# A change to a kernel

A Trainium2 kernel in raw Bass. Each change is traced through the code before it is run; then its result is given, and at the end why.

## The inputs

The reference program's inputs, by name, type and shape:

~~~text
x: float32 [4, 512, 256]
ctx_1024: float32 [4, 64, 256]
L0_attn_q_weight: float32 [256, 16, 16]
L0_attn_v_weight: float32 [256, 16, 16]
L0_attn_out_w: float32 [256, 256]
L0_attn_out_b: float32 [256]
L0_xattn_Wq: float32 [256, 1024]
L0_xattn_bq: float32 [1024]
L0_xattn_Wk: float32 [256, 1024]
L0_xattn_bk: float32 [1024]
L0_xattn_Wv: float32 [256, 1024]
L0_xattn_bv: float32 [1024]
L0_xattn_Wo: float32 [1024, 256]
L0_xattn_bo: float32 [256]
L0_ffn_Ws: float32 [256, 8]
L0_ffn_bs: float32 [8]
L0_ffn_W1: float32 [8, 256, 1024]
L0_ffn_b1: float32 [8, 1024]
L0_ffn_W2: float32 [8, 1024, 256]
L0_ffn_b2: float32 [8, 256]
~~~

## The kernel

This version passes the check below. Parts that the changes do not touch are left out, as marked.

~~~python
def build_program(nc, A, out):
    import concourse.bass as bass
    from concourse import mybir
    from concourse.alu_op_type import AluOpType as ALU
    from contextlib import ExitStack
    import numpy as np
    F32, F32R, BF16 = mybir.dt.float32, mybir.dt.float32r, mybir.dt.bfloat16
    I32, U32 = mybir.dt.int32, mybir.dt.uint32
    ACT = mybir.ActivationFunctionType
    AX = mybir.AxisListType
    P = 128
    T, B, D = A["x"].shape
    ROWS = T * B
    NT = ROWS // P
    NJ = B // P
    MC = D // P
    HS = A["L0_attn_q_weight"].shape[1]
    HD = D // HS
    CB, CK, _ = A["ctx_1024"].shape
# ... lines 20 to 23 left out
    E = A["L0_ffn_Ws"].shape[1]
    CAP = ROWS // E
    F = A["L0_ffn_W1"].shape[2]
    FC = F // P
    NH = CAP // P
# ... lines 29 to 31 left out
    SEARCHES = NBITS // 2
# ... lines 33 to 35 left out
    NV = 5
# ... lines 37 to 46 left out
    class At:
# ... lines 48 to 52 left out
        def within(self, count):
            return not isinstance(self.n, int) or 0 <= self.n < count
        @property
        def slot(self):
# ... lines 57 to 63 left out
    def wait(eng, sem, value):
        if isinstance(value, int) and value <= 0:
            return
        eng.wait_ge(sem, value)
    class Order:
        def __init__(self, eng, sem):
            self.eng, self.sem, self.base, self.k = eng, sem, 0, 0
        def __call__(self, ins):
            self.k += 1
            ins.then_inc(self.sem, 1)
            self.eng.wait_ge(self.sem, self.base + self.k)
# ... lines 75 to 81 left out
    with ctx:
        sem = lambda name: ctx.enter_context(nc.semaphore(name))
        def region(tensors, stack=None):
            got = [(stack or ctx).enter_context(nc.sbuf_tensor(n, s, d)) for n, s, d in tensors]
            return got if len(got) > 1 else got[0]
# ... lines 87 to 97 left out
        blk_ones, blk_tri = region([("blk_ones", [P, P], BF16), ("blk_tri", [P, P], BF16)])
        one_col = region([("one_col", [P, 2], F32)])
        neg_half = region([("neg_half", [P, NT], F32)])
        eps_col, warm = region([("eps_col", [P, 1], F32), ("warm", [P, 1], F32)])
        bias_cols, b1_cols = region([("bias_cols", [P, 3 * NC], F32), ("b1_cols", [P, E * FC], F32)])
        bo_bc, ws_sb, bs_bc = region([("bo_bc", [P, D], F32), ("ws_sb", [P, MC, E], F32), ("bs_bc", [P, E], F32)])
        stats, mv, rstd = region([("stats", [P, NT, 6], F32), ("mv", [P, NT, 2], F32), ("rstd", [P, NT], F32)])
        nmean = region([("nmean", [P, NT], F32)])
        stats3, mv3, rstd3 = region([("stats3", [P, 2, 6], F32), ("mv3", [P, 2, 2], F32), ("rstd3", [P, 2], F32)])
        mx, sums, rsum = region([("mx", [P, 2, HX], F32), ("sums", [P, 2, HX], F32), ("rsum", [P, 2, HX], F32)])
        gates, idx = region([("gates", [P, E, NH], F32), ("idx", [P, E, NH], U32)])
# ... lines 109 to 116 stand in the diff
        nmean3, neg_one = region([("nmean3", [P, 2], F32), ("neg_one", [P, 1], F32)])
        kT = region([("kT", [P, 2, CB * CK], F32)])
        (X,), (onehot, iota_rep, xg) = overlay(
            [("X", [P, NT, D], F32)],
            [("onehot", [P, 2, P, NT], BF16), ("iota_rep", [P, P, NT], BF16), ("xg", [P, 2, NH, D], F32)])
        (V_T,), (h_hi, h_lo) = overlay(
            [("V_T", [P, NC, CB, CK], F32)],
            [("h_hi", [P, FC, CAP], F32R), ("h_lo", [P, FC, CAP], F32R)])
# ... lines 125 to 144 left out
        (WqT, mixT, _, ctxT, Wv, Wo), late, ffn = overlay(
            [("WqT", [P, NC, D], F32), ("mixT", [P, MC, T, P], F32), ("room", [P, 2 * D], F32),
             ("ctxT", [P, MC, CB * CK], F32), ("Wv", [P, MC, HK], F32),
             ("Wo", [P, NC, D], F32)],
            [("prob", [P, 2, HX, CK], F32), ("xn2", [P, 2, D], F32), ("xT_hi", [P, 2, MC, P], F32R),
             ("xT_lo", [P, 2, MC, P], F32R), ("xn3", [P, 2, D], F32),
             ("PT_hi", [P, 2, NC, P], F32R), ("PT_lo", [P, 2, NC, P], F32R)],
# ... lines 152 to 165 stand in the diff
        banks += [q_banks[:, 2 * m:2 * m + 2].rearrange("p a n -> p (a n)") for m in range(2)]
        banks += [bank(i) for i in range(4, 8)]
        ex = banks[7][:, 0:(NP + 1) * HS].rearrange("p (a h) -> p a h", h=HS)
        den = banks[7][:, 128:128 + T * HS].rearrange("p (a h) -> p a h", h=HS)
        rden = banks[7][:, 256:256 + T * HS].rearrange("p (a h) -> p a h", h=HS)
        ld_x = [sem(f"ld_x{j}") for j in range(NJ)]
        ld = {n: sem(f"ld_{n}") for n in ("cols", "ctx", "wqa", "attw", "outb", "small", "wq", "wk", "wv")}
        xn3_stored = sem("xn3_stored")
        x2_stored = sem("x2_stored")
        ident_ready, mask_ready, consts_ready, ones_ready = (
            sem(n) for n in ("ident_ready", "mask_ready", "consts_ready", "ones_ready"))
        pool_order, dve_order, powers = sem("pool_order"), sem("dve_order"), sem("powers")
        full = [sem(f"full{b}") for b in range(8)]
        cols_ready, ctxT_ready, owT_ready, MT_ready, Nw_ready = (
            sem(n) for n in ("cols_ready", "ctxT_ready", "owT_ready", "MT_ready", "Nw_ready"))
        WqT_ready, bq_placed, kv_ready = (
            sem(n) for n in ("WqT_ready", "bq_placed", "kv_ready"))
        G_hi_ready, G_ready = (sem(n) for n in ("G_hi_ready", "G_ready"))
        V_ready = sem("V_ready")
        H_hi_ready, H_ready = sem("H_hi_ready"), sem("H_ready")
        var1_ready, rstd1_ready, xn1_ready, xnT_ready, q_ready = (
            sem(n) for n in ("var1_ready", "rstd1_ready", "xn1_ready", "xnT_ready", "q_ready"))
        dif_ready, sq_ready, dist_ready, ex_ready, weighted, summed, scaled, mixed, mixT_ready = (
            sem(n) for n in ("dif_ready", "sq_ready", "dist_ready", "ex_ready", "weighted", "summed", "scaled",
                             "mixed", "mixT_ready"))
        xb_ready, x1_ready, var2_ready, rstd2_ready = (
            sem(n) for n in ("xb_ready", "x1_ready", "var2_ready", "rstd2_ready"))
# ... lines 193 to 202 left out
        def block_turns(what, j):
            bank, by = {"T": (0, xnT_ready), "M": (0, mixT_ready), "q": (2, dif_ready), "y": (0, x1_ready)}[what]
# ... lines 205 to 239 left out
        v3 = lambda ap, a: ap.rearrange("p (a n) -> p a n", a=a)
        raw = lambda ap: ap.bitcast(F32)
# ... lines 242 to 248 left out
        def sp_part1(sp):
            def load_x(j):
                sp.dma_start(X[:, j::NJ, :], x_rows[:, j::NJ, :]).then_inc(ld_x[j], 16)
            load_x(0)
            sp.dma_start(wqa[:], wq_s).then_inc(ld["wqa"], 16)
            load_x(1)
            sp.dma_start(ctx_sb, ctx_rows).then_inc(ld["ctx"], 16)
            sp.dma_start(owa, ow_s).then_inc(ld["attw"], 16)
            sp.dma_start(wva, wv_s).then_inc(ld["attw"], 16)
            load_x(2)
            sp.dma_start(Wq[:], chunked(A["L0_xattn_Wq"])).then_inc(ld["wq"], 16)
            load_x(3)
            sp.dma_start(Wk[:], chunked(A["L0_xattn_Wk"])).then_inc(ld["wk"], 16)
            sp.dma_start(Wv[:], chunked(A["L0_xattn_Wv"])).then_inc(ld["wv"], 16)
            sp.dma_start(Wo[:], chunked(A["L0_xattn_Wo"])).then_inc(xn3_stored, 16)
# ... lines 264 to 279 left out
        def pool_more_tables(pool, order):
# ... lines 281 to 291 left out
            for r in range(SEARCHES):
                ins = g.memset(trials_f[:, r, 1:2], float(4 ** (SEARCHES - 1 - r)))
# ... lines 294 to 303 left out
            g.tensor_scalar(blk_half[:], blk_ones[:], 0.5, None, ALU.mult).then_inc(consts_ready, 1)
        def pool_part1(pool, order):
            g = nc.gpsimd
            power = Order(pool, powers)
            def inverse_std(tiles, var_ready, n, done):
# ... lines 309 to 313 left out
                g.tensor_scalar(nmean[:, tiles], nmean[:, tiles], -1.0, None, ALU.mult).then_inc(done, 1)
# ... lines 315 to 321 left out
            for s in range(NJ):
                if s >= 1:
                    pool.wait_ge(scaled, s)
                    g.tensor_tensor(acc[:], acc[:], q[:, (s - 1) % 2], ALU.add).then_inc(mixed, 1)
                pool.wait_ge(xn1_ready, T * (s + 1))
                g.tensor_tensor(X[:, s::NJ, :], X[:, s::NJ, :],
                                outb_bc[:].unsqueeze(1).to_broadcast([P, T, D]), ALU.add).then_inc(xb_ready, 1)
# ... lines 329 to 333 left out
            g.tensor_tensor(acc[:], acc[:], q[:, (NJ - 1) % 2], ALU.add).then_inc(mixed, 1)
# ... lines 335 to 341 left out
        def act_part1(act):
# ... lines 343 to 351 left out
            def xnT_evac(j):
                for m in range(MC):
                    ps = bank_full(act, f"T{j}{m}")
                    a.activation(xnT[:, m], v3(ps[:], T), ACT.Copy).then_inc(xnT_ready, 1)
            def q_evac(j, *halves):
                if j >= 2:
                    act.wait_ge(mixed, j - 1)
                for m in halves or range(2):
                    ps = bank_full(act, f"q{j}{m}")
                    a.activation(q[:, j % 2, 2 * m:2 * m + 2], v3(ps[:], 2), ACT.Copy).then_inc(q_ready, 1)
# ... lines 362 to 387 left out
            def mixT_evac(j):
                for m in range(MC):
                    ps = bank_full(act, f"M{j}{m}")
                    a.activation(mixT[:, m], v3(ps[:], T), ACT.Copy).then_inc(mixT_ready, 1)
            def G_evac(c):
                for h in range(2):
                    ps = bank_full(act, f"G{c}{h}")
                    a.activation(of_head(G_hi, c, h), by_chunk(ps), ACT.Copy, scale=DK ** -0.5).then_inc(G_hi_ready, 1)
# ... lines 396 to 408 left out
            a.activation(ctxT[:], v3(ps[:], MC), ACT.Copy).then_inc(ctxT_ready, 1)
# ... lines 410 to 414 left out
            a.activation(owT[:], v3(ps[:], MC), ACT.Copy).then_inc(owT_ready, 1)
            ps = bank_full(act, "cols")
            a.activation(bias_cols[:], ps[:, 0:3 * NC], ACT.Copy).then_inc(cols_ready, 1)
# ... lines 418 to 456 left out
        def dve_part1(dve, order):
            v = nc.vector
            def statistics(j, var_ready):
                for t in range(T):
                    ins = v.bn_stats(stats[:, t * NJ + j, :], X[:, t * NJ + j, :])
                order(ins)
                for t in range(T):
                    ins = v.bn_aggr(mv[:, t * NJ + j, :], stats[:, t * NJ + j, :])
# ... lines 465 to 472 left out
            def WqT_evac(k):
                ps = v3(bank_full(dve, f"WqT{k}")[:], 2)
                for c in range(2):
                    ins = v.tensor_scalar(WqT[:, 2 * k + c, 0:D - 1], ps[:, c, 0:D - 1], ps[:, c, D - 1:D], None,
# ... lines 477 to 499 left out
            def distances(s):
# ... lines 501 to 503 left out
                v.tensor_reduce(dist[:].rearrange("p a h -> p (a h)"),
                                sq[:].rearrange("p a (h d) -> p (a h) d", d=HD), AX.X, ALU.add).then_inc(dist_ready, 1)
            def weigh(s):
                dve.wait_ge(ex_ready, s + 1)
                for t, first, step in ((0, 0, 1), (1, 4, 1), (2, 1, 2), (3, 2, 1)):
                    ins = v.tensor_reduce(den[:, t], ex[:, first:first + 2 * step + 1:step].rearrange("p a h -> p h a"),
# ... lines 510 to 515 left out
                v.tensor_tensor(by_head(w), by_head(w),
                                ex[:, 0:NP].rearrange("p a h -> p (a h)").unsqueeze(2).to_broadcast([P, NP * HS, HD]),
                                ALU.mult).then_inc(weighted, 1)
# ... lines 519 to 521 left out
            for t in range(1, T):
                i = t * NJ
                v.tensor_scalar(xn1[:, t], X[:, i], mv[:, i, 0:1], rstd[:, i:i + 1], ALU.subtract,
                                ALU.mult).then_inc(xn1_ready, 1)
# ... lines 526 to 534 left out
            v.tensor_tensor(MTs[:], v3(ps[:, 0:MC * P], MC), mask16[:].unsqueeze(1).to_broadcast([P, MC, P]),
                            ALU.mult).then_inc(MT_ready, 1)
# ... lines 537 to 574 left out
            v.memset(masks[:, 1:2], (1 << LOW_BITS) - 1).then_inc(ones_ready, 1)
# ... lines 576 to 710 left out
        LEAD_T, LEAD, LAG = 3, 2, 1
        steps = lambda a, b: [At(0, k, NJ) for k in range(a, b)]
        DONE = LAG + 1
# ... lines 714 to 723 left out
        def pe_H(pe):
            t = nc.tensor
            def H_chunk(c):
                if c == 0:
                    pe.wait_ge(xn3_stored, 16)
# ... lines 729 to 737 left out
        def act_H(act):
            a = nc.scalar
            def H_chunk(c):
                for m in range(2):
                    ps = bank_full(act, f"H{c}{m}")
                    a.activation(H_hi[:, 2 * m:2 * m + 2, c], v3(ps[:], 2), ACT.Copy).then_inc(H_hi_ready, 1)
            return H_chunk
        def dve_H(dve):
            def H_chunk(c):
                for m in range(2):
                    ps = bank_full(dve, f"H{c}{m}")
                    dve.wait_ge(H_hi_ready, 2 * c + m + 1)
                    nc.vector.tensor_tensor(H_lo[:, 2 * m:2 * m + 2, c], v3(ps[:], 2), raw(H_hi[:, 2 * m:2 * m + 2, c]),
                                            ALU.subtract).then_inc(H_ready, 1)
            return H_chunk
        xn2_ready, T_full, xT_hi_ready, xT_ready = (sem(n) for n in ("xn2_ready", "T_full", "xT_hi_ready", "xT_ready"))
        scores_full, max_ready, shifted, exp_ready, rsum_ready, prob_ready = (
            sem(n) for n in ("scores_full", "max_ready", "shifted", "exp_ready", "rsum_ready", "prob_ready"))
        PT_full, PT_hi_ready, PT_ready = sem("PT_full"), sem("PT_hi_ready"), sem("PT_ready")
# ... lines 757 to 762 stand in the diff
            t.matmul(out_ps, hi, rhs_lo, start=False, stop=False)
            return t.matmul(out_ps, lo, rhs_hi, start=False, stop=last_one)
        def pe_step(pe, k):
            t = nc.tensor
            nxt, new, cur, done = k + LEAD_T, k + LEAD, k, k + (-DONE)
# ... lines 768 to 770 left out
            if cur.within(NT):
                s, n = cur.slot, cur.n
                pe.wait_ge(prob_ready, n + 1)
                wait(pe, PT_ready, 2 * n)
# ... lines 775 to 782 left out
            if nxt.within(NT):
                s, n = nxt.slot, nxt.n
                pe.wait_ge(xn2_ready, n + 1)
                wait(pe, xT_ready, n)
                for m in range(MC):
# ... lines 788 to 794 stand in the diff
                    mm = t.transpose(banks[6][:, D + m * P:D + (m + 1) * P], xn3[:, s, m * P:(m + 1) * P], ident[:])
            mm.then_inc(T_full, 1)
            if new.within(NT):
                s, n, b = new.slot, new.n, new.group
                pe.wait_ge(xT_ready, n + 1)
                wait(pe, shifted, n - 1)
                if n < 2:
                    pe.wait_ge(H_ready, max(H_last[2 * s:2 * s + 2]))
                for g in range(2):
                    cols = slice(g * 512, (g + 1) * 512)
# ... lines 805 to 808 left out
            if cur.within(NT):
                s, n, b = cur.slot, cur.n, cur.group
                wait(pe, x2_ready, n)
# ... lines 812 to 830 left out
        def act_step(act, k, H_chunk):
            a = nc.scalar
            ahead, nxt, new, cur, old, done = k + LEAD_T + 1, k + LEAD_T, k + LEAD, k, k + (-LAG), k + (-DONE)
            if cur.within(NT):
                s, n = cur.slot, cur.n
                for g in range(2):
                    act.wait_ge(PT_full, 2 * n + g + 1)
                    a.activation(PT_hi[:, s, 4 * g:4 * g + 4], v3(banks[4 + g][:], 4), ACT.Copy).then_inc(PT_hi_ready, 1)
            if done.within(NT):
                s, n = done.slot, done.n
                act.wait_ge(T_full, n + DONE + LEAD_T + 1)
                a.activation(xn3T[:, s], v3(banks[6][:, D:2 * D], MC), ACT.Copy).then_inc(xn3T_ready, 1)
            if nxt.within(NT):
                s, n = nxt.slot, nxt.n
                act.wait_ge(T_full, n + 1)
                wait(act, scores_full, n - 1)
                a.activation(xT_hi[:, s], v3(banks[6][:, 0:D], MC), ACT.Copy).then_inc(xT_hi_ready, 1)
            if ahead.within(NT) and ahead.n >= len(H_STEPS):
                s, n = ahead.slot, ahead.n
                act.wait_ge(T_full, n - 1)
                a.activation(xn2[:, s, 0:D - 1], X[:, n, 0:D - 1], ACT.Identity, bias=nmean[:, n:n + 1],
# ... lines 852 to 858 stand in the diff
                a.activation(xn3[:, s], X[:, n, :], ACT.Identity, bias=nmean3[:, s:s + 1],
                             scale=rstd3[:, s:s + 1]).then_inc(xn3_ready, 1)
            if new.within(NT):
                s, n = new.slot, new.n
                if k in H_STEPS and k.n in H_BEFORE_EXP:
                    H_chunk(H_BEFORE_EXP[k.n])
                act.wait_ge(shifted, n + 1)
                a.activation(prob[:, s], prob[:, s], ACT.Exp).then_inc(exp_ready, 1)
        def pool_step(pool, k, order):
            g = nc.gpsimd
            nxt, old, normed = k + LEAD_T, k + (-LAG), k + 1
            if old.within(NT):
# ... lines 871 to 880 stand in the diff
                g.tensor_tensor(prob[:, s], prob[:, s], rsum[:, s].unsqueeze(2).to_broadcast([P, HX, CK]),
                                ALU.mult).then_inc(prob_ready, 1)
            if nxt.within(NT):
                n = nxt.n
                pool.wait_ge(xn2_ready, n + 1)
                g.tensor_tensor(X[:, n, :], X[:, n, :], bo_bc[:], ALU.add).then_inc(x1b_ready, 1)
# ... lines 887 to 889 left out
        W1_loaded, W2_loaded = ([sem(f"{w}_loaded{p}") for p in range(PLACES)] for w in ("W1", "W2"))
        W1_hi_ready, W2_hi_ready, W1_ready, W2_ready, W1_late, W2_late = (
            sem(n) for n in ("W1_hi_ready", "W2_hi_ready", "W1_ready", "W2_ready", "W1_late", "W2_late"))
# ... lines 893 to 904 left out
        def W_high(act, nth):
            e, j, part = half(nth)
            p = e % PLACES
            if j < 2:
                act.wait_ge(scores_full, NJ * (e + 1))
                act.wait_ge(W1_loaded[p], 16)
                nc.scalar.activation(W1_hi[:, part, p], W1_raw[:, part, p], ACT.Copy).then_inc(W1_hi_ready, 1)
            else:
                act.wait_ge(out_full, NJ * (e + 1))
                act.wait_ge(W2_loaded[p], 16)
                nc.scalar.activation(W2_hi[:, p, part], W2_raw[:, p, part], ACT.Copy).then_inc(W2_hi_ready, 1)
        def W_low(pool, nth):
            e, j, part = half(nth)
# ... lines 918 to 922 left out
            nc.gpsimd.tensor_tensor(lo[at], W[at], raw(hi[at]), ALU.subtract).then_inc(ready, 1)
        def dve_step(dve, k, order):
            v = nc.vector
            nxt, new, cur, old, normed = k + LEAD_T, k + LEAD, k, k + (-LAG), k + 1
            if old.within(NT):
# ... lines 928 to 930 left out
                v.tensor_tensor(X[:, n, :], banks[7][:, 0:D], X[:, n, :], ALU.add).then_inc(x2_ready, 1)
                dve.wait_ge(x2_ready, n + 1)
            def PT_low():
                for g in range(2):
                    dve.wait_ge(PT_hi_ready, 2 * cur.n + g + 1)
                    c = slice(4 * g, 4 * g + 4)
                    v.tensor_tensor(PT_lo[:, cur.slot, c], v3(banks[4 + g][:], 4), raw(PT_hi[:, cur.slot, c]),
                                    ALU.subtract).then_inc(PT_ready, 1)
            if not new.within(NT):
# ... lines 940 to 945 stand in the diff
                    dve.wait_ge(exp_ready, normed.n + 1)
                    order(v.tensor_reduce(sums[:, normed.slot], prob[:, normed.slot], AX.X, ALU.add))
                    v.reciprocal(rsum[:, normed.slot], sums[:, normed.slot]).then_inc(rsum_ready, 1)
            else:
                if normed.within(NT):
                    dve.wait_ge(exp_ready, normed.n + 1)
                    last = v.tensor_reduce(sums[:, normed.slot], prob[:, normed.slot], AX.X, ALU.add)
                if old.within(NT):
                    last = v.bn_stats(stats3[:, s], X[:, n, :])
                if old.within(NT) or normed.within(NT):
                    order(last)
                if normed.within(NT):
                    v.reciprocal(rsum[:, normed.slot], sums[:, normed.slot]).then_inc(rsum_ready, 1)
                if old.within(NT):
                    v.bn_aggr(mv3[:, s], stats3[:, s]).then_inc(var3_ready, 1)
                if cur.within(NT):
                    PT_low()
            if nxt.within(NT):
                s, n = nxt.slot, nxt.n
                dve.wait_ge(xT_hi_ready, n + 1)
                v.tensor_tensor(xT_lo[:, s], v3(banks[6][:, 0:D], MC), raw(xT_hi[:, s]), ALU.subtract).then_inc(xT_ready, 1)
            if new.within(NT):
                s, n = new.slot, new.n
                dve.wait_ge(scores_full, n + 1)
                wait(dve, PT_full, 2 * (n - 1))
                for g in range(2):
                    hs = slice(8 * g, 8 * g + 8)
                    ps = v3(sc(s)[g][:], 8)
                    v.tensor_reduce(mx[:, s, hs], ps, AX.X, ALU.max).then_inc(max_ready, 1)
                for g in range(2):
                    hs = slice(8 * g, 8 * g + 8)
                    ps = v3(sc(s)[g][:], 8)
                    dve.wait_ge(max_ready, 2 * n + g + 1)
                    ins = v.tensor_tensor(prob[:, s, hs], ps, mx[:, s, hs].unsqueeze(2).to_broadcast([P, 8, CK]),
                                          ALU.subtract)
# ... lines 981 to 987 stand in the diff
                    sp.wait_ge(x2_ready, n + 1)
                    sp.dma_start(out_rows[:, n - NJ + 1:n + 1, :], X[:, n - NJ + 1:n + 1, :]).then_inc(x2_stored, 16)
                    sp.wait_ge(out_full, n + 1)
                    load_W2(sp, n // NJ)
                if n % NJ == 1:
                    sp.wait_ge(scores_full, NJ * (n // NJ + 1))
                    load_W1(sp, n // NJ)
# ... lines 995 to 998 left out
        def act_part2(act):
            H_of = act_H(act)
            def H_chunk(c):
                for nth, chunks in enumerate(H_BEFORE_ACT):
                    if c == chunks[0]:
                        act.wait_ge(rstd2_ready, nth + 1)
                        wait(act, T_full, nth - 1)
# ... lines 1006 to 1016 left out
        tried_ready, signs_ready = sem("tried_ready"), sem("signs_ready")
        shifted3, exp3_ready, probs_ready, keysT_full, count_full, count_ready = (
            sem(n) for n in ("shifted3", "exp3_ready", "probs_ready", "keysT_full", "count_full",
                             "count_ready"))
        ranks_ready, offsets_full, pos_ready, posT_full, vals_split = (
            sem(n) for n in ("ranks_ready", "offsets_full", "pos_ready", "posT_full", "vals_split"))
        iota_ready = sem("iota_ready")
        flat3 = lambda ap: ap.rearrange("p a b -> p (a b)")
# ... lines 1025 to 1034 left out
        def dve_part3(dve, order):
            v = nc.vector
            dve.wait_ge(logits_full, DONE)
            order(v.tensor_tensor(logits[:], v3(banks[7][:, D:D + NT * E], NT),
                                  bs_bc[:].unsqueeze(1).to_broadcast([P, NT, E]), ALU.add))
            order(v.tensor_reduce(rowmax[:], logits[:], AX.X, ALU.max))
            v.tensor_tensor(logits[:], logits[:], rowmax[:].unsqueeze(2).to_broadcast([P, NT, E]),
                            ALU.subtract).then_inc(shifted3, 1)
            dve.wait_ge(exp3_ready, 1)
            order(v.tensor_reduce(rowmax[:], logits[:], AX.X, ALU.add))
# ... lines 1045 to 1054 stand in the diff
            dve.wait_ge(tried_ready, 1)
            tried, searched = trials_f[:, 0], high[:]
            for r in range(SEARCHES):
                for b in range(1, 3):
                    ins = v.tensor_scalar(flags_all[:, b - 1], searched, tried[:, b:b + 1], None, ALU.is_ge, ALU.add,
                                          accum_out=cnt[:, b - 1:b])
                ins.then_inc(count_ready, 1)
                new = r + 1 in (HIGH_ROUNDS, SEARCHES)
                if r == 0:
                    v.tensor_tensor(bits[:, 1], patterns, masks[:, 1:2].to_broadcast([P, P]), ALU.bitwise_and)
# ... lines 1065 to 1074 left out
                if not new:
                    v.scalar_tensor_tensor(out=trial[:], in0=steps_f[:, r], scalar=reached[:], in1=known,
                                           op0=ALU.mult, op1=ALU.add).then_inc(tried_ready, 1)
                    dve.wait_ge(tried_ready, r + 2)
                    tried = trial
                else:
                    order(v.scalar_tensor_tensor(out=thr[:], in0=step, scalar=reached[:], in1=tried[:, 0:1],
                                                 op0=ALU.mult, op1=ALU.add))
                if r + 1 == HIGH_ROUNDS:
                    v.scalar_tensor_tensor(out=keys[:], in0=high[:], scalar=thr[:], in1=low[:],
                                           op0=ALU.subtract, op1=ALU.add).then_inc(tried_ready, 1)
                    dve.wait_ge(tried_ready, r + 2)
# ... lines 1087 to 1116 stand in the diff
            v.tensor_scalar(halves[0][:, a:b], second[:, a:b], 0.5, None, ALU.is_lt)
            order(v.tensor_scalar(halves[1][:, a:b], second[:, a:b], 0.5, None, ALU.is_ge))
            for h in range(NH):
                v.tensor_tensor(vals_h[:, a:b, :, h], vals[:, a:b],
                                halves[h][:, a:b].unsqueeze(3).to_broadcast([P, b - a, NT, NV]), ALU.mult)
        def act_part3(act):
            act.wait_ge(shifted3, 1)
            nc.scalar.activation(logits[:], logits[:], ACT.Exp).then_inc(exp3_ready, 1)
# ... lines 1125 to 1136 left out
        def pool_part3(pool, order):
# ... lines 1138 to 1150 left out
            order(g.tensor_tensor(rest[:], rest[:], vals[:, :, :, 3], ALU.subtract))
            g.tensor_copy(vals[:, :, :, 4], rest[:]).then_inc(vals_split, 1)
        def pe_part3(pe):
            t = nc.tensor
            pe.wait_ge(probs_ready, 1)
            t.transpose(banks[0][:, 0:P], flat3(probs[:]), ident[:]).then_inc(keysT_full, 1)
            for r in range(SEARCHES):
                pe.wait_ge(count_ready, r + 1)
                t.matmul(banks[1][:, 0:3], blk_ones[:], cnt[:], start=True, stop=False)
# ... lines 1160 to 1178 stand in the diff
            sp.wait_ge(logits_full, DONE)
            sp.wait_ge(xn3_stored, 16 * NT + 16)
            sp.dma_start(b2_bc[:], row_broadcast(A["L0_ffn_b2"].rearrange("e d -> (e d)"), E * D)
                         .rearrange("p (e d) -> p e d", e=E)).then_inc(b2_loaded, 16)
            for e in range(PLACES, E):
                sp.wait_ge(up_full, (FC // 2) * (e - PLACES + 1))
                load_W1(sp, e)
                sp.wait_ge(down_full, NH * (e - PLACES + 1))
                load_W2(sp, e)
# ... lines 1188 to 1206 stand in the diff
                list_of(x)
            transposes(EXPERTS[0])
            list_of(FIRST_LISTS[-1])
            for k in EXPERTS:
# ... lines 1211 to 1217 stand in the diff
                        bank = banks[f // 2]
                        if f % 2 == 0:
                            wait(pe, h_ready, (FC // 2) * (e - 1) + f // 2 + 1)
# ... lines 1221 to 1226 stand in the diff
                            mm.then_inc(up_full, 1)
                if nxt.within(E):
                    transposes(nxt)
                for h in range(NH):
                    if cur.within(E):
                        e, s = cur.n, cur.slot
                        if h == 0:
                            wait_W2(pe, e)
                        wait(pe, y_ready, NH * (e - 1) + h + 1)
                        for f in range(FC):
                            if h == 0 and f % 2 == 0:
                                pe.wait_ge(h_ready, (FC // 2) * e + f // 2 + 1)
                            hs = slice(h * P, (h + 1) * P)
                            mm = product3(banks[6 + h][:, 0:D], h_hi[:, f, hs], h_lo[:, f, hs], W2_hi[:, p, f], W2_lo[:, p, f],
                                          f == 0, f == FC - 1)
                            if ahead.within(E) and h == NH - 1 and f == FC // 2 - 1:
                                list_of(ahead)
                        mm.then_inc(down_full, 1)
        def act_part4(act):
            a = nc.scalar
            def xgT_high(x):
# ... lines 1248 to 1254 stand in the diff
                if cur.within(E):
                    e = cur.n
                    for g in range(FC // 2):
                        n = (FC // 2) * e + g
                        act.wait_ge(up_full, n + 1)
                        wait(act, h_ready, n - 1)
                        for f in (2 * g, 2 * g + 1):
                            ins = a.activation(hbuf[:, g % 2, f % 2], banks[g][:, (f % 2) * CAP:(f % 2 + 1) * CAP],
                                               ACT.Gelu_apprx_tanh, bias=b1_cols[:, e * FC + f:e * FC + f + 1])
                        ins.then_inc(gelu_ready, 1)
                if nxt.within(E):
                    xgT_high(nxt)
                if cur.within(E) and PLACES <= (k + 3).n < E:
# ... lines 1268 to 1270 left out
                    for m in range(MC):
                        a.activation(W1_hi[:, m, p], W1_raw[:, m, p], ACT.Copy).then_inc(W1_hi_ready, 1)
                    act.wait_ge(W2_loaded[p], 32)
                    for part in (slice(0, FC // 2), slice(FC // 2, FC)):
                        a.activation(W2_hi[:, p, part], W2_raw[:, p, part], ACT.Copy).then_inc(W2_hi_ready, 1)
        def pool_part4(pool, order):
            g = nc.gpsimd
            def gather(x):
                e, s = x.n, x.slot
                pool.wait_ge(idx_ready, e + 1)
                wait(pool, xgT_full, e - 1)
# ... lines 1282 to 1288 stand in the diff
            for k in EXPERTS:
                nxt2, cur = k + 2, k
                if nxt2.within(E):
                    gather(nxt2)
                if cur.within(E):
# ... lines 1294 to 1296 left out
                    for h in range(NH):
                        pool.wait_ge(y_ready, NH * e + h + 1)
                        if h == 0:
                            wait(pool, added, 16 * NH * e)
                        g.indirect_dma_start(out_flat, bass.IndirectOffsetOnAxis(ap=idx[:, e, h:h + 1], axis=0),
                                             ybuf[:, h], None, bounds_check=ROWS - 1, oob_is_err=True,
                                             compute_op=ALU.add).then_inc(added, 16)
            pool.wait_ge(added, 16 * NH * E)
        def dve_part4(dve, order):
            v = nc.vector
            dve.wait_ge(iota_ready, 1)
            def outputs(e):
                dve.wait_ge(b2_loaded, 16)
                wait(dve, added, 16 * NH * e)
                for h in range(NH):
                    ins = v.tensor_scalar(ybuf[:, h], b2_bc[:, e], gates[:, e, h:h + 1], None, ALU.mult)
                ins.then_inc(yb_ready, 1)
                dve.wait_ge(yb_ready, e + 1)
                for h in range(NH):
                    dve.wait_ge(down_full, NH * e + h + 1)
                    v.scalar_tensor_tensor(out=ybuf[:, h], in0=banks[6 + h][:, 0:D], scalar=gates[:, e, h:h + 1],
                                           in1=ybuf[:, h], op0=ALU.mult, op1=ALU.add).then_inc(y_ready, 1)
            LOW_AT = [[(1, 3)], [(2, 3)], [(1, 4), (2, 4)], [(1, 5)], [(2, 5), (1, 6)], [(2, 6), (1, 7)], [(2, 7)], []]
            def W_low_late(layer, e):
                p = e % PLACES
                W, hi, lo, hi_ready, late = ((W1_raw, W1_hi, W1_lo, W1_hi_ready, W1_late) if layer == 1 else
                                             (W2_raw, W2_hi, W2_lo, W2_hi_ready, W2_late))
                dve.wait_ge(hi_ready, 2 * (e + 1))
                at = (slice(None), slice(None), p) if layer == 1 else (slice(None), p)
# ... lines 1326 to 1333 stand in the diff
                order(v.tensor_copy(list_sb[:, s], v3(banks[5][:, 0:NH * NV], NH)))
                v.scalar_tensor_tensor(out=idx[:, e], in0=list_sb[:, s, :, 0], scalar=float(P), in1=list_sb[:, s, :, 1],
                                       op0=ALU.mult, op1=ALU.add).then_inc(idx_ready, 1)
# ... lines 1337 to 1345 stand in the diff
            split_vals_beside_pool(2, E, order)
            onehot_of(FIRST_LISTS[2])
            onehot_of(FIRST_LISTS[3])
            read_list(FIRST_LISTS[2])
            xgT_low(EXPERTS[0])
            read_list(FIRST_LISTS[3])
            for k in EXPERTS:
                ahead, nxt, cur = k + LISTS_AHEAD, k + 1, k
                if cur.within(E):
                    e = cur.n
                    for g_ in range(FC // 2):
                        n = (FC // 2) * e + g_
                        dve.wait_ge(gelu_ready, n + 1)
                        if g_ == 0:
                            wait(dve, down_full, NH * e)
                        fs = slice(2 * g_, 2 * g_ + 2)
                        v.tensor_copy(h_hi[:, fs], hbuf[:, g_ % 2]).then_inc(h_hi_ready, 1)
                        dve.wait_ge(h_hi_ready, n + 1)
                        v.tensor_tensor(h_lo[:, fs], hbuf[:, g_ % 2], raw(h_hi[:, fs]), ALU.subtract).then_inc(h_ready, 1)
# ... lines 1365 to 1424 left out
~~~

## The check

Each version is built for the chip and then run in the instruction-level simulator with its race detector on. The run must end, and the outputs must be finite and agree with the reference within bounds. A version can fail by a data race, a semaphore race, a deadlock, NaN or inf, wrong values, a read of memory that it has not written, or a refusal by the build. The simulator fills memory that was never written with NaN and refuses most reads of bytes that still belong to an earlier tile. The race detector takes semaphore waits and drains, with what follows from them, as order. Queue order serves between TensorE's matmuls and transposes, except in the row-tile case below; on another engine it does not order a compute instruction's write after an earlier compute instruction's read, whatever the distance. It also counts as data races, when nothing orders them, two engines on one PSUM bank and 32-partition quadrant, reads included; two matmuls from different row tiles of one tiling mode into one bank and quadrant; and two Pool instructions in which different Q7 cores both read or both write the same 16 partitions, the cores being counted from each operand's start partition. A wait on an engine's compute instruction covers its earlier compute instructions. Most reads of SBUF or PSUM bytes last written under another tensor's name are refused, padding included.

## Change 1, to the kernel above

~~~diff
--- before.py
+++ after.py
@@ -109,8 +109,7 @@
         trials_f, steps_f, turned = region([("trials_f", [P, SEARCHES, 5], F32), ("steps_f", [P, SEARCHES, 5], F32),
                                             ("turned", [P, 5], F32)])
         blk_half, sgn, signs = region([("blk_half", [P, P], BF16), ("sgn", [P, 1], BF16), ("signs", [P, P], BF16)])
-        masks, bits, high, low = region([("masks", [P, 2], I32), ("bits", [P, 2, P], I32), ("high", [P, P], F32),
-                                         ("low", [P, P], F32)])
+        masks, high, low = region([("masks", [P, 2], I32), ("high", [P, P], F32), ("low", [P, P], F32)])
         probs = region([("probs", [P, E, NT], F32)])
         flags_all = region([("flags_all", [P, 3, P], BF16)])
         xn3T = region([("xn3T", [P, 2, MC, P], F32)])
@@ -152,14 +151,13 @@
             [("xgT_hi", [P, 2, MC, CAP], F32R), ("xgT_lo", [P, 2, MC, CAP], F32R), ("hbuf", [P, 2, 2, CAP], F32),
              ("ybuf", [P, 2, D], F32), ("keys", [P, P], F32), ("thr", [P, 1], F32), ("trial", [P, 5], F32),
              ("base", [P, 5], F32), ("reached", [P, 1], F32), ("flags", [P, 3], F32),
-             ("cnt", [P, 3], BF16), ("gt", [P, P], F32),
-             ("eq", [P, P], F32), ("rank_gt", [P, P], F32), ("rank_eq", [P, P], F32), ("ones_f", [P, P], F32),
+             ("cnt", [P, 3], BF16), ("taken", [P, 2, P], F32), ("ranks", [P, 2, P], F32), ("ones_f", [P, 2, P], F32),
              ("offs", [P, 4], F32), ("vals", [P, E, NT, NV], BF16), ("vals_h", [P, E, NT, NH, NV], BF16),
              ("posm", [P, E, NT], BF16), ("second", [P, E, NT], F32), ("list_sb", [P, 2, NH, NV], F32),
              ("rest", [P, E, NT], F32), ("b2_bc", [P, E, D], F32), ("logits", [P, NT, E], F32), ("rowmax", [P, NT], F32)])
         prob, xn2, xT_hi, xT_lo, xn3, PT_hi, PT_lo = late
-        (xgT_hi, xgT_lo, hbuf, ybuf, keys, thr, trial, base, reached, flags, cnt, gt, eq,
-         rank_gt, rank_eq, ones_f, offs, vals, vals_h, posm, second, list_sb, rest, b2_bc, logits, rowmax) = ffn
+        (xgT_hi, xgT_lo, hbuf, ybuf, keys, thr, trial, base, reached, flags, cnt, taken,
+         ranks, ones_f, offs, vals, vals_h, posm, second, list_sb, rest, b2_bc, logits, rowmax) = ffn
         bank = lambda i: ctx.enter_context(nc.psum_tensor(f"bank{i}", [P, 512], F32))
         banks = [bank(0), bank(1)]
         q_banks = ctx.enter_context(nc.psum_tensor("q_banks", [P, T, D], F32))
@@ -757,6 +755,9 @@
         x1b_ready, out_full, x2_ready, var3_ready, rstd3_ready, xn3_ready = (
             sem(n) for n in ("x1b_ready", "out_full", "x2_ready", "var3_ready", "rstd3_ready", "xn3_ready"))
         xn3T_ready, logits_full = sem("xn3T_ready"), sem("logits_full")
+        last_xn3_ready = sem("last_xn3_ready")
+        def xn3_of(n):
+            return (xn3_ready, n + 1) if n < NT - 1 else (last_xn3_ready, 1)
         def product3(out_ps, hi, lo, rhs_hi, rhs_lo, first, last_one):
             t = nc.tensor
             t.matmul(out_ps, hi, rhs_hi, start=first, stop=False)
@@ -788,7 +789,7 @@
                     mm = t.transpose(banks[6][:, m * P:(m + 1) * P], xn2[:, s, m * P:(m + 1) * P], ident[:])
             if done.within(NT):
                 s, n = done.slot, done.n
-                pe.wait_ge(xn3_ready, n + 1)
+                pe.wait_ge(*xn3_of(n))
                 if not nxt.within(NT):
                     pe.wait_ge(xT_ready, NT)
                 for m in range(MC):
@@ -852,7 +853,7 @@
                              scale=rstd[:, n:n + 1]).then_inc(xn2_ready, 1)
             for nth in halves_at(k):
                 W_high(act, nth)
-            if old.within(NT):
+            if old.within(NT - 1):
                 s, n = old.slot, old.n
                 act.wait_ge(rstd3_ready, n + 1)
                 act.wait_ge(xn3_stored, 16 * n + 16)
@@ -871,10 +872,14 @@
                 s, n = old.slot, old.n
                 pool.wait_ge(var3_ready, n + 1)
                 order(g.tensor_tensor(rstd3[:, s:s + 1], mv3[:, s, 1:2], eps_col[:], ALU.add))
-                g.tensor_tensor(nmean3[:, s:s + 1], mv3[:, s, 0:1], neg_one[:], ALU.mult)
-                order(g.tensor_tensor(rstd3[:, s:s + 1], rstd3[:, s:s + 1], neg_half[:, 0:1], ALU.pow))
-                g.tensor_tensor(nmean3[:, s:s + 1], nmean3[:, s:s + 1], rstd3[:, s:s + 1],
-                                ALU.mult).then_inc(rstd3_ready, 1)
+                if n == NT - 1:
+                    g.tensor_tensor(rstd3[:, s:s + 1], rstd3[:, s:s + 1], neg_half[:, 0:1],
+                                    ALU.pow).then_inc(rstd3_ready, 1)
+                else:
+                    g.tensor_tensor(nmean3[:, s:s + 1], mv3[:, s, 0:1], neg_one[:], ALU.mult)
+                    order(g.tensor_tensor(rstd3[:, s:s + 1], rstd3[:, s:s + 1], neg_half[:, 0:1], ALU.pow))
+                    g.tensor_tensor(nmean3[:, s:s + 1], nmean3[:, s:s + 1], rstd3[:, s:s + 1],
+                                    ALU.mult).then_inc(rstd3_ready, 1)
             if normed.within(NT):
                 s, n = normed.slot, normed.n
                 pool.wait_ge(rsum_ready, n + 1)
@@ -940,6 +945,12 @@
                 if old.within(NT):
                     order(v.bn_stats(stats3[:, s], X[:, n, :]))
                     v.bn_aggr(mv3[:, s], stats3[:, s]).then_inc(var3_ready, 1)
+                    if n == NT - 1:
+                        dve.wait_ge(var3_ready, NT)
+                        dve.wait_ge(rstd3_ready, NT)
+                        dve.wait_ge(xn3_stored, 16 * NT)
+                        v.tensor_scalar(xn3[:, s], X[:, n, :], mv3[:, s, 0:1], rstd3[:, s:s + 1], ALU.subtract,
+                                        ALU.mult).then_inc(last_xn3_ready, 1)
                 if cur.within(NT):
                     PT_low()
                 if normed.within(NT):
@@ -981,7 +992,7 @@
                 ins.then_inc(shifted, 1)
         def sp_part2(sp):
             for n in range(NT):
-                sp.wait_ge(xn3_ready, n + 1)
+                sp.wait_ge(*xn3_of(n))
                 sp.wait_ge(xn3_stored, 16 * n + 16)
                 sp.dma_start(xn3_tiles[:, n, :], xn3[:, n % 2]).then_inc(xn3_stored, 16)
                 if n % NJ == NJ - 1:
@@ -1045,10 +1056,12 @@
             order(v.reciprocal(rowmax[:], rowmax[:]))
             v.tensor_tensor(probs[:].rearrange("p e i -> p i e"), logits[:],
                             rowmax[:].unsqueeze(2).to_broadcast([P, NT, E]), ALU.mult).then_inc(probs_ready, 1)
-            v.memset(ones_f[:], 1.0)
+            order(v.memset(ones_f[:], 1.0))
+            v.memset(ones_f[:, 1, 0:1], 0.0)
             dve.wait_ge(keysT_full, 1)
             dve.wait_ge(ones_ready, 1)
             patterns = banks[0][:, 0:P].bitcast(I32)
+            bits = v3(banks[0][:, P:3 * P].bitcast(I32), 2)
             order(v.tensor_tensor(bits[:, 0], patterns, masks[:, 0:1].to_broadcast([P, P]), ALU.bitwise_and))
             v.memset(cnt[:, 2:3], float(P // 2))
             v.tensor_copy(high[:], bits[:, 0]).then_inc(tried_ready, 1)
@@ -1087,30 +1100,28 @@
                     tried, searched = trials_f[:, r + 1], keys[:]
             t_f = thr[:]
             dve.wait_ge(xn3_stored, 16 * NT + 16)
-            v.tensor_scalar(gt[:], keys[:], t_f, None, ALU.is_gt)
-            order(v.tensor_scalar(eq[:], keys[:], t_f, None, ALU.is_equal))
-            v.tensor_tensor_scan(rank_gt[:], ones_f[:], gt[:], 0.0, ALU.mult, ALU.add)
-            order(v.tensor_tensor_scan(rank_eq[:], ones_f[:], eq[:], 0.0, ALU.mult, ALU.add))
-            v.tensor_copy(cnt[:, 0:1], rank_gt[:, P - 1:P])
-            v.tensor_copy(cnt[:, 1:2], rank_eq[:, P - 1:P]).then_inc(ranks_ready, 1)
+            v.tensor_scalar(taken[:, 0], keys[:], t_f, None, ALU.is_gt)
+            order(v.tensor_scalar(taken[:, 1], keys[:], t_f, None, ALU.is_equal))
+            order(v.tensor_tensor_scan(flat3(ranks[:]), flat3(ones_f[:]), flat3(taken[:]), 0.0, ALU.mult, ALU.add))
+            v.tensor_copy(cnt[:, 0:2], ranks[:, :, P - 1]).then_inc(ranks_ready, 1)
             dve.wait_ge(offsets_full, 1)
-            order(v.tensor_copy(offs[:, 0:3], banks[1][:, 8:11]))
-            order(v.tensor_tensor(offs[:, 1:2], offs[:, 1:2], offs[:, 2:3], ALU.add))
-            v.scalar_tensor_tensor(out=rank_gt[:], in0=rank_gt[:], scalar=offs[:, 0:1], in1=gt[:], op0=ALU.add, op1=ALU.mult)
-            order(v.scalar_tensor_tensor(out=rank_eq[:], in0=rank_eq[:], scalar=offs[:, 1:2], in1=eq[:],
-                                         op0=ALU.add, op1=ALU.mult))
-            v.tensor_tensor(keys[:], rank_gt[:], rank_eq[:], ALU.add).then_inc(pos_ready, 1)
+            order(v.tensor_copy(offs[:, 0:2], banks[1][:, 8:10]))
+            for k in range(2):
+                ins = v.scalar_tensor_tensor(out=ranks[:, k], in0=ranks[:, k], scalar=offs[:, k:k + 1], in1=taken[:, k],
+                                             op0=ALU.add, op1=ALU.mult)
+            order(ins)
+            v.tensor_tensor(keys[:], ranks[:, 0], ranks[:, 1], ALU.add).then_inc(pos_ready, 1)
             dve.wait_ge(posT_full, 1)
             posT = v3(banks[0][:, 0:P], E)
             order(v.tensor_scalar(second[:], posT, P + 0.5, None, ALU.is_ge))
             order(v.scalar_tensor_tensor(out=posm[:], in0=second[:], scalar=-float(P), in1=posT, op0=ALU.mult, op1=ALU.add))
             dve.wait_ge(vals_split, 1)
-            split_vals(0, 2, order)
-        def split_vals(a, b, order):
-            v = nc.vector
-            both = second[:, a:b].unsqueeze(3).to_broadcast([P, b - a, NT, NV])
-            order(v.tensor_tensor(vals_h[:, a:b, :, 1], vals[:, a:b], both, ALU.mult))
-            v.tensor_tensor(vals_h[:, a:b, :, 0], vals[:, a:b], vals_h[:, a:b, :, 1], ALU.subtract)
+            split_vals_by_position(0)
+        def split_vals_by_position(e):
+            posT = v3(banks[0][:, 0:P], E)[:, e].unsqueeze(2).to_broadcast([P, NT, NV])
+            for h, op in enumerate((ALU.is_lt, ALU.is_ge)):
+                nc.vector.scalar_tensor_tensor(out=vals_h[:, e, :, h], in0=posT, scalar=P + 0.5, in1=vals[:, e],
+                                               op0=op, op1=ALU.mult)
         def split_vals_beside_pool(a, b, order):
             v = nc.vector
             halves = [v3(banks[1][:, (h + 1) * P:(h + 2) * P], E) for h in range(NH)]
@@ -1160,19 +1171,27 @@
                 pe.wait_ge(signs_ready, r + 1)
                 t.matmul(banks[1][:, 2:3], blk_half[:], sgn[:], start=False, stop=True).then_inc(count_full, 1)
             pe.wait_ge(ranks_ready, 1)
-            t.matmul(banks[1][:, 8:10], blk_tri[:], cnt[:, 0:2], start=True, stop=True)
-            t.matmul(banks[1][:, 10:11], blk_ones[:], cnt[:, 0:1], start=True, stop=True).then_inc(offsets_full, 1)
+            t.matmul(banks[1][:, 8:10], blk_tri[:], cnt[:, 0:2], start=True, stop=False)
+            t.matmul(banks[1][:, 9:10], blk_ones[:], cnt[:, 0:1], start=False, stop=True).then_inc(offsets_full, 1)
             pe.wait_ge(pos_ready, 1)
             t.transpose(banks[0][:, 0:P], keys[:], ident[:]).then_inc(posT_full, 1)
         onehot_ready, list_full, idx_ready, gates_ready = (
             sem(n) for n in ("onehot_ready", "list_full", "idx_ready", "gates_ready"))
-        gathered = [sem("gathered0"), sem("gathered1")]
+        gathered = [[sem(f"gathered{s}{h}") for h in range(NH)] for s in range(2)]
         xgT_full, xgT_hi_ready, xgT_ready = sem("xgT_full"), sem("xgT_hi_ready"), sem("xgT_ready")
         gelu_ready, h_hi_ready, h_ready, y_ready, yb_ready, b2_loaded = (
             sem(n) for n in ("gelu_ready", "h_hi_ready", "h_ready", "y_ready", "yb_ready", "b2_loaded"))
         up_full, down_full = sem("up_full"), sem("down_full")
         added = sem("added")
         EXPERTS = [At(0, e, 2) for e in range(E)]
+        def xgT_parts(e):
+            return MC + e
+        def xgT_bank(e, m):
+            return banks[3][:, 0:CAP] if e == 0 and m > 0 else banks[4][:, m * CAP:(m + 1) * CAP]
+        def chunks_of(e):
+            if e == 0:
+                return [(slice(m, m + 1), xgT_bank(e, m).unsqueeze(1)) for m in range(MC)]
+            return [(slice(0, MC), v3(banks[4][:], MC))]
         LISTS_AHEAD = 4
         FIRST_LISTS = [At(0, e, 2) for e in range(LISTS_AHEAD)]
         def sp_part4(sp):
@@ -1188,19 +1207,22 @@
         def pe_part4(pe):
             t = nc.tensor
             def list_of(x):
-                pe.wait_ge(onehot_ready, x.n + 1)
+                pe.wait_ge(onehot_ready, x.n + 1 if x.n == 0 else x.n + 2)
                 wait(pe, gates_ready, x.n)
                 for i in range(NT):
+                    if x.n == 0 and i == NT // 2:
+                        pe.wait_ge(onehot_ready, 2)
                     mm = t.matmul(banks[5][:, 0:NH * NV], onehot[:, x.slot, :, i],
                                   vals_h[:, x.n, i].rearrange("p h v -> p (h v)"), start=i == 0, stop=i == NT - 1)
                 mm.then_inc(list_full, 1)
             def transposes(x):
                 e, s = x.n, x.slot
-                pe.wait_ge(gathered[s], 32 * (e // 2 + 1))
-                wait(pe, xgT_ready, e)
-                for m in range(MC):
-                    for h in range(NH):
-                        mm = t.transpose(banks[4][:, m * CAP + h * P:m * CAP + (h + 1) * P],
+                if e > 0:
+                    pe.wait_ge(xgT_ready, xgT_parts(e - 1))
+                for h in range(NH):
+                    pe.wait_ge(gathered[s][h], 16 * (e // 2 + 1))
+                    for m in range(MC):
+                        mm = t.transpose(xgT_bank(e, m)[:, h * P:(h + 1) * P],
                                          xg[:, s, h, m * P:(m + 1) * P], ident[:])
                 mm.then_inc(xgT_full, 1)
             for x in FIRST_LISTS[:-1]:
@@ -1211,7 +1233,7 @@
                 ahead, nxt, cur = k + LISTS_AHEAD, k + 1, k
                 if cur.within(E):
                     e, s = cur.n, cur.slot
-                    pe.wait_ge(xgT_ready, e + 1)
+                    pe.wait_ge(xgT_ready, xgT_parts(e) if e > 0 else 1)
                     p = e % PLACES
                     wait_W1(pe, e)
                     for f in range(FC):
@@ -1221,6 +1243,8 @@
                         o = bank[:, (f % 2) * CAP:(f % 2 + 1) * CAP]
                         fs = slice(f * P, (f + 1) * P)
                         for m in range(MC):
+                            if e == 0 and f == 0 and m == MC - 1:
+                                pe.wait_ge(xgT_ready, xgT_parts(0))
                             mm = product3(o, W1_hi[:, m, p, fs], W1_lo[:, m, p, fs], xgT_hi[:, s, m], xgT_lo[:, s, m],
                                           m == 0, m == MC - 1)
                         if f % 2:
@@ -1248,7 +1272,8 @@
                 e, s = x.n, x.slot
                 act.wait_ge(xgT_full, e + 1)
                 wait(act, up_full, (FC // 2) * (e - 1))
-                a.activation(xgT_hi[:, s], v3(banks[4][:], MC), ACT.Copy).then_inc(xgT_hi_ready, 1)
+                for m, bank in chunks_of(e):
+                    a.activation(xgT_hi[:, s, m], bank, ACT.Copy).then_inc(xgT_hi_ready, 1)
             xgT_high(EXPERTS[0])
             for k in EXPERTS:
                 nxt, cur = k + 1, k
@@ -1282,7 +1307,7 @@
                 for h in range(NH):
                     g.indirect_dma_start(xg[:, s, h], None, xn3_dram,
                                          bass.IndirectOffsetOnAxis(ap=idx[:, e, h:h + 1], axis=0),
-                                         bounds_check=ROWS - 1, oob_is_err=False).then_inc(gathered[s], 16)
+                                         bounds_check=ROWS - 1, oob_is_err=False).then_inc(gathered[s][h], 16)
             pool.wait_ge(xn3_stored, 16 * NT + 16)
             gather(EXPERTS[0])
             gather(EXPERTS[1])
@@ -1326,8 +1351,11 @@
                 v.tensor_tensor(lo[at], W[at], raw(hi[at]), ALU.subtract).then_inc(late, 1)
             def onehot_of(x):
                 wait(dve, list_full, x.n - 1)
-                v.tensor_tensor(onehot[:, x.slot], posm[:, x.n].unsqueeze(1).to_broadcast([P, P, NT]), iota_rep[:],
-                                ALU.is_equal).then_inc(onehot_ready, 1)
+                for part in (slice(0, NT // 2), slice(NT // 2, NT)) if x.n == 0 else (slice(0, NT),):
+                    tiles = part.stop - part.start
+                    v.tensor_tensor(onehot[:, x.slot, :, part],
+                                    posm[:, x.n, part].unsqueeze(1).to_broadcast([P, P, tiles]), iota_rep[:, :, part],
+                                    ALU.is_equal).then_inc(onehot_ready, 1)
             def read_list(x):
                 e, s = x.n, x.slot
                 dve.wait_ge(list_full, e + 1)
@@ -1337,9 +1365,12 @@
                 v.tensor_reduce(gates[:, e], list_sb[:, s, :, 2:NV], AX.X, ALU.add).then_inc(gates_ready, 1)
             def xgT_low(x):
                 e, s = x.n, x.slot
-                dve.wait_ge(xgT_hi_ready, e + 1)
-                v.tensor_tensor(xgT_lo[:, s], v3(banks[4][:], MC), raw(xgT_hi[:, s]), ALU.subtract).then_inc(xgT_ready, 1)
+                for m, bank in chunks_of(e):
+                    dve.wait_ge(xgT_hi_ready, m.stop if e == 0 else xgT_parts(e))
+                    v.tensor_tensor(xgT_lo[:, s, m], bank, raw(xgT_hi[:, s, m]),
+                                    ALU.subtract).then_inc(xgT_ready, 1)
             onehot_of(FIRST_LISTS[0])
+            split_vals_by_position(1)
             onehot_of(FIRST_LISTS[1])
             read_list(FIRST_LISTS[0])
             read_list(FIRST_LISTS[1])
~~~

### Trace

1. Hunks in order.
   - `bits` leaves SBUF.
   - `gt/eq/rank_gt/rank_eq` become `taken`, `ranks`, and `ones_f` becomes [P,2,P].
   - New `last_xn3_ready` and `xn3_of`; PE and SP waits use them, and ACT's normalisation stops before tile NT-1.
   - Pool gives only rstd for the last tile; DVE writes the last `xn3`.
   - `ones_f` gets two memsets, and `bits` goes to bank 0 columns 128 to 383.
   - One scan replaces two; `offs` takes two columns; `split_vals_by_position` replaces `split_vals`.
   - The offsets matmuls accumulate in column 9 of bank 1.
   - `gathered` is per slot and half; `xgT_parts`, `xgT_bank` and `chunks_of` are new.
   - PE and DVE part 4 waits are recounted; expert 0's `onehot` comes in two parts.

2. Sizes. `v3(banks[4][:], MC)` with `m * CAP` and `banks[f // 2]` fit D=256, MC=2, CAP=256, NH=2, E=8, NT=16, FC=8, HX=16, CK=64, NC=8.

3. `bits` in PSUM: is it legal, and does anyone else touch bank 0? The AND reads `patterns` (PSUM) and `masks` (SBUF), so one PSUM input, and writes int32. The Trainium skill's PSUM page allows VectorE writes of 4-byte dtypes. The `bits[:, 0]` write is inside `order` before `high` reads it. `bits[:, 1]` now lies in PSUM, which GpSimd cannot access, so its consumer, which is left out, fits DVE rather than Pool. PE next writes bank 0 after `pos_ready`, a later DVE instruction. From the `bits` writes until the up projections, no other writer appears.

4. Overlay offsets. In `late`, `xn3` is bytes 14336 to 16384 (8192+2048+2048+2048 before it). In `ffn`, `keys` begins at 14336 and `cnt` ends near 14914. Then `taken` reaches about 15940, `ranks` 16964 and `ones_f` 17988. Does the early memset of `ones_f`, issued before `xn3_stored` 272, hit the last store? It starts, as before, beyond 16384 and in `PT_hi`, whose use ended before `logits_full`. `taken` and `ranks` follow the wait for 272. The rest shifts 512 bytes; `rowmax` ends near 31972, below late's 32768. SBUF falls by the 1024 bytes of `bits`.

5. The scan. State is `ones*state + taken`; at flat element 128 the multiplier is 0.0, so the second half restarts. The first memset is ordered before the zero; the zero precedes many waited DVE instructions. `taken[:, 0]` is covered by the `order` on `taken[:, 1]`. The scan is ordered before `ranks[:, :, P - 1]`, shape [P,2], is copied to `cnt[:, 0:2]`. In-place `ranks` writes come after `offsets_full`, hence after `ranks_ready`.

6. Offsets. The first matmul starts over columns 8:10 and sets their bits; the second, `start=False` on 9:10, adds the total of `cnt[:, 0:1]`. The skill's PSUM page says that a matmul without `first_mm` adds where the bit is set. Column 9 becomes tri(eq) plus the total of gt, the old sum `offs[1]+offs[2]`. No matmul over column 8 has `stop=True`; the count group in columns 0:3 closes through 2:3 only in the same manner, and the skill says `last_mm` has no observable effect on hardware.

7. Last `xn3` on DVE, k=16, n=15, s=1. Own `var3_ready` 16, Pool's `rstd3_ready` 16, then `xn3_stored` 256. The Wo load gives 16 and store n leaves 16(n+2), so 256 means store 14 is done and slot 1's store 13 too. Does PE still read slot 1 for tile 13? Those transposes are in PE's step 15, ahead of that step's output matmuls. DVE's `x2` add reads `banks[7][:, 0:D]` for n=15; its wait stands in lines 928 to 930, left out, and the read needs `out_full` 16, which covers the transposes. Two F32 pointer scalars give (X-mean)*rstd, which matches ACT's bias form.

8. Could that wait deadlock? Pool's step 16 starts with `var3_ready` 16, already incremented by DVE, and needs nothing later from DVE. Store 14 needs `xn3_ready` 15, from ACT's step 15. SP's tile 13 wait needs `scores_full` 16, already met on PE by then. `xn3_ready` now tops at 15, and both printed waits go through `xn3_of`. Waits in left-out lines cannot be checked.

9. `onehot_ready` counts: expert 0 gives 1 and 2, expert 1 gives 3, expert n gives n+2. `list_of` waits 1 then, at i=8, 2; others wait n+2. For expert 1, `split_vals_by_position(1)` precedes `onehot_of` 1, so count 3 covers its `vals_h`. For expert 0, count 1 covers `vals_h[:, 0]`, written earlier. Values: `posT` below 128.5 keeps `vals` in half 0, otherwise half 1, matching the subtraction form. `posT` is the only PSUM input.

10. Is bank 0 still read by `split_vals_by_position(1)` when up projection 0 writes it? PE first waits `xgT_ready` 1, from `xgT_low(0)`, later on DVE; the skill's PSUM page has the engine queue strictly FIFO and the check's rule covers earlier instructions. Closed.

11. Expert 0's banks. Transposes put m=0 in bank 4 and m=1 in bank 3; `xgT_full` follows all four. ACT reads bank 4, then bank 3, while DVE reads bank 4 after `xgT_hi_ready` 1 and bank 3 after 2: no shared bank at once. Does up projection f=6 enter bank 3 early? Its `h_ready` wait is 4*(-1)+3+1=0, none. But f=0, m=1 waits `xgT_ready` 2, DVE's last read of bank 3. Bank 3's earlier scores were read by DVE before the lists' increments.

12. Later experts: `xgT_parts(1)`=3, `xgT_parts(7)`=9; increments total 2+7=9. `transposes(1)` waits 2, `transposes(7)` waits 8. DVE waits 3 and 9 on `xgT_hi_ready`, same totals. Shapes: `xgT_hi[:, s, 0:1]` and the unsqueezed bank are [P,1,256].

13. `gathered[s][h]`: 16*(e//2+1). Gather 2 waits `xgT_full` 1, after PE passed gather 0's waits, so no increment can meet an older wait. One DMA per semaphore in flight.

14. Weighing: no printed line gives a fault. The riskiest new access is bank 3 for expert 0's second chunk, closed by `pe.wait_ge(xgT_ready, xgT_parts(0))`; next is DVE's write to `xn3` slot 1, resting on the output wait. What remains is any left-out wait on a recounted semaphore. The forecast is a pass.

Verdict before the run: it passes the check (chance of passing: 85 in 100).

### Result

The version passed the check. It also gave the right result on a Trainium2 chip.

## Why change 1 passed

A near version failed with a data race:

~~~text
RaceCondition: Single-core race (core 0)
WRITE(cnt) without proper synchronization with prior op READ(xn3) that updates xn3_stored to 256, but this WRITE only waited on xn3_stored >= 240. The prior op is SDMA packets on HWDGE queue of SP (qSPDynamicHW) engines 0,1,2,3,4,5,6,7,8,9,10,11,12,13,14,15 (#36 on engine 0).
Prior Instruction I-128 :  SP DMACopy wait:S[xn3_stored]>=240 out=[dt.float32@xn3_rows_set+458752:[[256, 128], [1, 256]]] in=[dt.float32@xn3_set:[[512, 128], [1, 256]]] queue=qSPDynamicHW mode=Copy oob_is_err=True cce_op=AluOpType.bypass single_packet=False ant_dge_precooked=True  update:S[xn3_stored]+=16
[cut]
~~~

From that version to this one (the hunks that bear on the fault; 4 others are left out):

~~~diff
--- before.py
+++ after.py
@@ -949,5 +949,5 @@
                         dve.wait_ge(var3_ready, NT)
                         dve.wait_ge(rstd3_ready, NT)
-                        dve.wait_ge(xn3_stored, 16 * (NT - 1))
+                        dve.wait_ge(xn3_stored, 16 * NT)
                         v.tensor_scalar(xn3[:, s], X[:, n, :], mv3[:, s, 0:1], rstd3[:, s:s + 1], ALU.subtract,
                                         ALU.mult).then_inc(last_xn3_ready, 1)
~~~

The fragile place is DVE's new last normalisation. The old ACT code waited `xn3_stored` for 16*15+16 = 256 before tile 15. DVE part 3 followed that through `logits_full`, whose increments stand in left-out lines. The change moves the tile to DVE and must carry the wait along: `dve.wait_ge(xn3_stored, 16 * NT)`, again 256.

For DVE's own write to `xn3` slot 1, 240 would cover the earlier store: the Wo load gives 16, store n brings 16(n+2), and store 13 gives 240. But `cnt` shares bytes with slot 0. By the printed order and shapes, `xn3` starts at 14336 and slot 0 ends at 15360; `cnt` ends near 14914. DVE writes `cnt` (likely first `v.memset(cnt[:, 2:3], float(P // 2))`) well before part 3's wait for 272.

The near version waited only `16 * (NT - 1)` = 240. Its message names that pair: WRITE(cnt) against the store with output offset 458752 = 14*32768, tile 14, reading slot 0 and bringing `xn3_stored` to 256. With 256, DVE itself has waited for that store before any part 3 write. Store 15 reads slot 1, where `taken` and `ranks` come only after 272.

The deciding rule is the check's: a compute engine's write over bytes that an SP DMA reads needs a wait covering that read. The Trainium skill's DMA page agrees that only the full increment means a transfer has finished.

The trace in hindsight. The forecast was right, but the trace did not say why 256 is needed. Step 7 read the wait only as protection for slot 1 ("store 14 is done and slot 1's store 13 too"), and for slot 1 alone store 13 is enough, which 240 would also give. Step 4 had the needed bytes, `xn3` from 14336 and `cnt` ending near 14914, yet tested only `ones_f` among the early writers, and step 14 did not name `cnt` over slot 0.

Step 7's ordering of PE's tile 13 transposes rests on a wait in left-out lines. Step 11's "Bank 3's earlier scores" rests on left-out `sc`, and step 3 on an unseen consumer of `bits[:, 1]`. The simulator pass settles those for the check; the separate chip run gave the right result.

To carry over. When a producer moves to another engine, list every later write that relied on the old producer's waits, including writes to tensors overlaid on its buffer, and confirm that the new wait's count covers the last DMA read of those bytes.
